# A change to a kernel

A Trainium2 kernel in raw Bass. Each change is traced through the code before it is run; then its result is given, and at the end why.

## The inputs

The reference program's inputs, by name, type and shape:

~~~text
L0_attn_x: float32 [8, 512, 128]
L0_attn_Wq: float32 [128, 128]
L0_attn_bq: float32 [128]
L0_attn_Wk: float32 [128, 128]
L0_attn_bk: float32 [128]
L0_attn_Wv: float32 [128, 128]
L0_attn_bv: float32 [128]
L0_attn_Wo: float32 [128, 128]
L0_attn_bo: float32 [128]
L0_ffn_Ws1: float32 [128, 512]
L0_ffn_bs1: float32 [512]
L0_ffn_Ws2: float32 [256, 128]
L0_ffn_bs2: float32 [128]
L0_ffn_We1: float32 [12, 128, 768]
L0_ffn_be1: float32 [12, 768]
L0_ffn_We2: float32 [12, 384, 128]
L0_ffn_be2: float32 [12, 128]
L0_ffn_Wr: float32 [128, 12]
L0_ffn_br: float32 [12]
L1_attn_ln1_g: float32 [128]
L1_attn_ln1_b: float32 [128]
L1_attn_Wq: float32 [128, 1024]
L1_attn_Wk: float32 [128, 1024]
L1_attn_Wv: float32 [128, 1024]
L1_attn_Wo: float32 [1024, 128]
L1_attn_ln2_g: float32 [128]
L1_attn_ln2_b: float32 [128]
L1_attn_Wf1: float32 [128, 512]
L1_attn_Wf2: float32 [512, 128]
L1_ffn_W_fc: float32 [512, 128]
L1_ffn_ln_w: float32 [512]
L1_ffn_ln_b: float32 [512]
L1_ffn_W_proj: float32 [128, 512]
L2_attn_keys: float32 [1, 512, 128]
L2_attn_values: float32 [1, 512, 128]
L2_attn_Wq_w: float32 [128, 128]
L2_attn_Wq_b: float32 [128]
L2_attn_Wk_w: float32 [128, 128]
L2_attn_Wk_b: float32 [128]
L2_attn_Wv_w: float32 [128, 128]
L2_attn_Wv_b: float32 [128]
L2_ffn_gate_w: float32 [12, 128]
L2_ffn_expert_bias: float32 [12]
L2_ffn_w1: float32 [8, 256, 128]
L2_ffn_w2: float32 [8, 128, 256]
L3_attn_w_qkv: float32 [128, 384]
L3_attn_b_qkv: float32 [384]
L3_attn_a_q: float32 [8, 16]
L3_attn_b_q: float32 [16, 8]
L3_attn_a_v: float32 [8, 16]
L3_attn_b_v: float32 [16, 8]
L3_attn_w_proj: float32 [128, 128]
L3_attn_b_proj: float32 [128]
L3_ffn_w_freq_real: float32 [128, 128]
L3_ffn_w_freq_imag: float32 [128, 128]
L3_ffn_bias: float32 [128]
~~~

## The kernel

This version passes the check below. Parts that the changes do not touch are left out, as marked.

~~~python
from contextlib import ExitStack
import concourse.bass as bass
import numpy as np
from concourse import mybir
F32 = mybir.dt.float32
BF16 = mybir.dt.bfloat16
U32 = mybir.dt.uint32
ALU = mybir.AluOpType
ACT = mybir.ActivationFunctionType
AX = mybir.AxisListType
P = 128
B = 8
T = 512
NT = T // P
H = 16
HD = P // H
GH = 4
NG = H // GH
LN_EPS = 1e-5
MASKED = -1e30
DECAY_ROWS = 4
PARTS = 3
MAX_ROW = 96
class Flag:
    def __init__(self, sem, per, lead=1, first=0):
        self.sem, self.per, self.lead, self.first = sem, per, lead, first
    def upto(self, turn, k):
        return turn * self.per + (self.lead * self.per + k)
    def wait(self, engine, turn, k=None):
        engine.wait_ge(self.sem, self.upto(turn, self.per if k is None else k))
class Chain:
    def __init__(self, signal, engine, turn):
        self.flag, self.engine, self.turn, self.n = signal, engine, turn, 0
# ... lines 34 to 37 left out
    def wait(self):
        self.flag.wait(self.engine, self.turn, self.n)
    def end(self):
        assert self.n == self.flag.per, (self.n, self.flag.per)
class Stage:
    def __init__(self, nc, ctx, tag):
        self.nc, self.ctx, self.tag, self.flags, self.sems = nc, ctx, tag, [], []
    def sb(self, name, shape, dt=F32):
        return self.ctx.enter_context(self.nc.sbuf_tensor(f"{self.tag}_{name}", shape, dt))
    def ps(self, name, shape):
        return self.ctx.enter_context(self.nc.psum_tensor(f"{self.tag}_{name}", shape, F32))
# ... lines 49 to 51 left out
    def flag(self, name, per, lead=1, first=0):
        s = Flag(self.sem(name), per, lead, first)
        self.flags.append(s)
        return s
    def credit(self):
        with self.nc.Block() as block:
            @block.sync
            def _(sp):
                for s in self.flags:
                    if s.lead + s.first:
                        sp.sem_inc(s.sem, (s.lead + s.first) * s.per)
# ... lines 63 to 69 left out
def stand(engine, passed):
    engine.sem_inc(passed, 1)
def turns(engine, n):
    return engine.Fori(0, n)
def batch(array, b):
    return array[:, bass.ds(b, 1), :, :].rearrange("p a t d -> p (a t) d")
class Load:
    def __init__(self, m, G, src, normalised=True, affine=None):
# ... lines 78 to 80 left out
        self.psX = m.ps("psX", [P, T])
# ... lines 82 to 85 left out
    def scalar(self, e, b):
        self.turned.wait(e, b - 1)
        self.x_kept.wait(e, b - 1)
        x = batch(self.src, b)
        if not self.normalised:
            e.activation(self.xs[:], x, ACT.Copy).then_inc(self.xs_ready.sem, 1)
            return
        for t in range(NT):
            last = e.activation(self.xs[:, t, :], x[:, t, :], ACT.Identity,
                                scale=self.G.rstd[:, bass.ds(b, 1), t], bias=self.G.shift[:, bass.ds(b, 1), t])
        last.then_inc(self.xs_ready.sem, 1)
    def pool(self, e, b):
        self.xs_ready.wait(e, b)
        e.tensor_copy(batch(self.src, b), self.xs[:]).then_inc(self.x_kept.sem, 1)
# ... lines 100 to 105 left out
    def vector(self, e, b, users):
        self.turned.wait(e, b)
        for s in users:
            s.wait(e, b - 1)
        out, turned = self.xT[:].rearrange("d (p t) -> d t p", t=NT), self.psX[:].rearrange("d (t p) -> d t p", t=NT)
        if self.affine is None:
            e.tensor_copy(out, turned).then_inc(self.xT_ready.sem, 1)
        else:
            gain, offset = self.affine
            e.tensor_scalar(out, turned, gain[:, 0:1], offset[:, 0:1], ALU.mult, ALU.add)\
             .then_inc(self.xT_ready.sem, 1)
# ... lines 117 to 126 left out
    def vector(self, e, b, row):
        self.summed.wait(e, b)
        stand(e, self.passed)
        for t in range(NT):
            last = e.bn_stats(self.stats[:, t, :], row[:, t, :])
        last.then_inc(self.stat.sem, 1)
        self.stat.wait(e, b)
        stand(e, self.passed)
        for t in range(NT):
            last = e.bn_aggr(self.mv[:, t, :], self.stats[:, t, :])
        last.then_inc(self.aggregated.sem, 1)
        self.aggregated.wait(e, b)
        e.tensor_copy(batch(self.G.mv, b), self.mv[:]).then_inc(self.mv_kept.sem, 1)
    def finish(self, e, sem):
        G = self.G
        self.mv_kept.wait(e, B - 1)
        rstd, shift = G.rstd[:, 0:B, :], G.shift[:, 0:B, :]
        e.tensor_scalar(rstd, G.mv[:, 0:B, :, 1], LN_EPS, None, ALU.add).then_inc(sem, 1)
        e.wait_ge(sem, 1)
        e.tensor_tensor(rstd, rstd, G.minus_half[:, 0:B, :], ALU.pow).then_inc(sem, 1)
        e.wait_ge(sem, 2)
        e.tensor_tensor(shift, G.mv[:, 0:B, :, 0], rstd, ALU.mult).then_inc(sem, 1)
        e.wait_ge(sem, 3)
        e.tensor_scalar(shift, shift, -1.0, None, ALU.mult).then_inc(sem, 1)
        e.wait_ge(sem, 4)
class Globals:
    pass
def setup(nc, ctx, a):
    G = Globals()
    m = Stage(nc, ctx, "g")
    G.X = m.sb("X", [P, B + 1, NT, P])
    G.X1 = m.sb("X1", [P, B + 1, NT, P])
    G.mv = m.sb("mv", [P, B + 1, NT, 2])
    G.rstd = m.sb("rstd", [P, B + 1, NT])
    G.shift = m.sb("shift", [P, B + 1, NT])
    G.minus_half = m.sb("minus_half", [P, B + 1, NT])
    G.ident = m.sb("ident", [P, P])
    G.identb = m.sb("identb", [P, P], BF16)
    loaded, filled = m.sem("loaded"), m.sem("filled")
    with nc.Block() as block:
        @block.sync
        def _(sp):
            sp.dma_start(G.ident[:], a["c_ident"]).then_inc(loaded, 16)
            sp.dma_start(G.X[:, 0:B, :, :], a["L0_attn_x"].rearrange("b (p t) d -> p b t d", t=NT)).then_inc(loaded, 16)
            sp.wait_ge(loaded, 32)
        @block.gpsimd
        def _(pool):
            pool.memset(G.rstd[:], 1.0)
            pool.memset(G.X[:, B, :, :], 0.0)
            pool.memset(G.X1[:, B, :, :], 0.0)
            pool.memset(G.mv[:, B, :, :], 0.0)
            pool.memset(G.shift[:], 0.0)
            pool.memset(G.minus_half[:], -0.5).then_inc(filled, 1)
        @block.vector
        def _(dve):
            dve.wait_ge(loaded, 32)
            dve.tensor_copy(G.identb[:], G.ident[:]).then_inc(filled, 1)
    return G
def project(nc, G, tag, src, n, q=None, k=None, v=None, normalised=True):
    with ExitStack() as ctx:
        m = Stage(nc, ctx, tag)
        load = Load(m, G, src, normalised)
        sides = [s for s in (q, k) if s]
        loaded, prepared = m.sem("loaded"), m.sem("prepared")
        nload = 0
        for i, s in enumerate(sides):
            s["W"] = m.sb(f"W{i}", [P, P])
            s["bias"] = m.sb(f"bias{i}", [P, 1])
            s["sbias"] = m.sb(f"sbias{i}", [P, 1])
# ... lines 196 to 202 stand in the diff
            s["mixed"] = m.flag(f"mixed{i}", 1)
            s["full_ready"] = m.flag(f"full_ready{i}", 1)
# ... lines 205 to 212 stand in the diff
            bvc = m.sb("bvc", [P, 1])
            psV = m.ps("psV", [P, NT, P])
            vraw = m.sb("vraw", [P, T]) if v["mix"] else None
            v_projected = m.flag("v_projected", 1)
            v_raw_ready = m.flag("v_raw_ready", 1)
            v_mixed = m.flag("v_mixed", 1)
            v_added = m.flag("v_added", 1)
            v_ready = m.flag("v_ready", 1)
# ... lines 221 to 226 stand in the diff
                for s in sides:
                    sp.dma_start(s["W"][:], s["w"]).then_inc(loaded, 16)
                    sp.dma_start(s["bias"][:], s["b"].rearrange("(p a) -> p a", a=1)).then_inc(loaded, 16)
                if v:
                    sp.dma_start(Wv[:], v["w"]).then_inc(loaded, 16)
# ... lines 232 to 245 stand in the diff
            def _(act):
                act.preload_act_table(ACT.Identity)
# ... lines 248 to 254 stand in the diff
                        act.activation(vraw[:], psV[:].rearrange("p t d -> p (t d)"), ACT.Identity,
                                       bias=bvc[:, 0:1]).then_inc(v_raw_ready.sem, 1)
                    for s in sides:
                        if s["mix"] is not None:
                            s["projected"].wait(act, b)
                            s["mixed"].wait(act, b - 1)
                            act.activation(s["raw"][:], s["ps"][:], ACT.Identity,
                                           bias=s["bias"][:, 0:1]).then_inc(s["raw_ready"].sem, 1)
                            s["mixed"].wait(act, b)
                            kw = dict(scale=s["scale"])
                        else:
                            s["projected"].wait(act, b)
# ... lines 267 to 290 stand in the diff
                        pe.matmul(s["ps"][:], s["W"][:], xT[:], start=True, stop=True)\
                          .then_inc(s["projected"].sem, 1)
                    if v:
                        v_added.wait(pe, b - 1)
                        if v["mix"] is None:
                            for t in range(NT):
                                last = pe.matmul(psV[:, t, :], xT[:, t * P:(t + 1) * P], Wv[:],
                                                 start=True, stop=True)
                            last.then_inc(v_projected.sem, 1)
                        else:
                            pe.matmul(psV[:].rearrange("p t d -> p (t d)"), Wv[:], xT[:], start=True, stop=True)\
                              .then_inc(v_projected.sem, 1)
                            v_raw_ready.wait(pe, b)
                            for t in range(NT):
                                last = pe.matmul(psV[:, t, :], vraw[:, t * P:(t + 1) * P], v["mix"][:],
                                                 start=True, stop=True)
                            last.then_inc(v_mixed.sem, 1)
                    for s in sides:
                        if s["mix"] is not None:
                            s["raw_ready"].wait(pe, b)
# ... lines 311 to 316 stand in the diff
                for s in sides:
                    dve.tensor_scalar(s["sbias"][:], s["bias"][:], s["scale"], None, ALU.mult)\
                       .then_inc(prepared, 1)
# ... lines 320 to 326 stand in the diff
                        if v["mix"] is None:
                            dve.tensor_tensor(out, psV[:], bv[:].unsqueeze(1).broadcast_to([P, NT, P]), ALU.add)\
                               .then_inc(v_added.sem, 1)
                        else:
                            dve.tensor_copy(out, psV[:]).then_inc(v_added.sem, 1)
# ... lines 332 to 354 stand in the diff
        m = Stage(nc, ctx, tag)
        KC = 1 if shared_keys else 2
        QS = Stacked(m, "QS", 2).tiles
        KS = Stacked(m, "KS", KC).tiles
        VA = [m.sb(f"VA{i}", [P, NT, H, 32]) for i in range(KC)]
        PT = [m.sb(f"PT{i}", [P, GH, T]) for i in range(2)]
        negmax = [m.sb(f"negmax{i}", [P, GH, NT]) for i in range(2)]
        mrest = m.sb("mrest", [NT * GH, P])
        mparts = m.sb("mparts", [NT * GH, PARTS, P], BF16)
        Osb = m.sb("Osb", [P, T])
        rden = m.sb("rden", [P, NT, GH, 1])
        masks = m.sb("masks", [P, 2, P], BF16)
        psA = [m.ps(f"psA{i}", [P, T]) for i in range(3)]
        psB = [m.ps(f"psB{i}", [P, T]) for i in range(3)]
        psO = m.ps("psO", [P, T])
        psT = m.ps("psT", [P, T])
        queries_in = m.flag("queries_in", 16 * PARTS * PARTS)
        keys_in = m.flag("keys_in", 16 * PARTS * PARTS)
        values_in = m.flag("values_in", 1)
        row_scores = m.flag("row_scores", 16)
        maxed = m.flag("maxed", 16)
        max_turned = m.flag("max_turned", 1)
        max_split = m.flag("max_split", 4)
        max_in = m.flag("max_in", 16 * PARTS)
        col_scores = m.flag("col_scores", 16)
        exped = m.flag("exped", 16)
        weighted = m.flag("weighted", 4, lead=5)
        out_copied = m.flag("out_copied", 1, first=-1)
        out_turned = m.flag("out_turned", 1, lead=2, first=-1)
        out_scaled = m.flag("out_scaled", 2, lead=3, first=-1)
        constant = m.sem("constant")
        cleared = m.sem("cleared")
        m.credit()
        def tokens(t):
            return slice(t * P, (t + 1) * P)
        BANK = [0, 1, 2] * 4 + [0, 1, 0, 2]
        def before(n):
            return max(k for k in range(n - 16, n) if BANK[k % 16] == BANK[n])
        with nc.Block() as block:
            @block.gpsimd
            def _(pool):
                for tile in QS + KS:
                    pool.memset(tile[:], 0.0)
                pool.memset(O[:, B + 1, :, :], 0.0)
                for tile in VA:
                    last = pool.memset(tile[:], 0.0)
                last.then_inc(cleared, 1)
            @block.sync
            def _(sp):
                sp.wait_ge(cleared, 1)
                if causal:
                    for tile in QS:
                        sp.dma_start(tile[0:DECAY_ROWS, :, :], a["c_qdecay"]).then_inc(constant, 16)
                    for tile in KS:
                        sp.dma_start(tile[0:DECAY_ROWS, :, :], a["c_kdecay"]).then_inc(constant, 16)
# ... lines 410 to 412 left out
            def _(dve):
                dve.wait_ge(cleared, 1)
                for tile in KS:
                    dve.memset(tile[MAX_ROW:MAX_ROW + PARTS, :, :], 1.0)
                for tile in VA:
                    dve.memset(tile[:, :, :, HD:HD + 1], 1.0)
                dve.memset(psO[:], 1.0)
        def slots(body):
            def walk(engine):
                with engine.Fori(0, B - 2, 2) as b:
                    for i in range(2):
                        body(engine, b + i, i, False, False)
                for i in range(2):
                    body(engine, B - 2 + i, i, i == 1, i == 1)
            return walk
        with nc.Block() as block:
            @block.sync
            def _(sp):
                def load(b, i, first=False):
                    if not first:
                        col_scores.wait(sp, 4 * (b - 2) + 3)
                    for j in range(PARTS):
                        for row, src in stack_rows(qparts, b, True, j):
                            sp.dma_start(QS[i][row:row + HD, :, :], src).then_inc(queries_in.sem, 16)
                        if not shared_keys:
                            for row, src in stack_rows(kparts, b, False, j):
                                sp.dma_start(KS[i][row:row + HD, :, :], src).then_inc(keys_in.sem, 16)
                if shared_keys:
                    for j in range(PARTS):
                        for row, src in stack_rows(kparts, 0, False, j):
                            sp.dma_start(KS[0][row:row + HD, :, :], src).then_inc(keys_in.sem, 16)
                load(0, 0, True)
                def max_rows(b, i, g):
                    for j, steps in enumerate((1, 3, 4)):
                        max_split.wait(sp, 4 * b + g, steps)
                        dst = QS[i][MAX_ROW + j:MAX_ROW + j + 1, GH * g:GH * g + GH, :]
                        sp.dma_start(dst, mparts[:, j, :]).then_inc(max_in.sem, 16)
                def body(sp, b, i, last, _):
                    max_rows(b, i, 0)
                    if not last:
                        load(b + 1, (i + 1) % 2)
                    for g in range(1, NG):
                        max_rows(b, i, g)
                slots(body)(sp)
            @block.gpsimd
            def _(pool):
                if shared_keys:
                    src = Vc[:, 0, :, :].rearrange("p t (h d) -> p t h d", d=HD)
                    pool.tensor_copy(VA[0][:, :, :, 0:HD], src).then_inc(values_in.sem, 1)
                else:
                    def body(pool, b, i, last, _):
                        weighted.wait(pool, 4 * (b - 2) + 3)
                        src = Vc[:, bass.ds(b, 1), :, :].rearrange("p a t (h d) -> p (a t) h d", d=HD)
                        pool.tensor_copy(VA[i][:, :, :, 0:HD], src).then_inc(values_in.sem, 1)
                    slots(body)(pool)
            @block.tensor
            def _(pe):
# ... lines 470 to 535 left out
                def body(pe, b, i, last, _):
                    for g in range(NG):
                        G4 = 4 * b + g
                        ahead = not (last and g >= 2)
                        end = last and g == NG - 1
                        ai, ag = (i, g + 2) if g < 2 else ((i + 1) % 2, g - 2)
                        if g == 2 and ahead:
                            operands(b + 1)
                        if g == 0 and not shared_keys:
                            values_in.wait(pe, b)
                        for u in range(units):
                            if u == 2:
                                turn_out(G4 - 1, end)
                            if u < units - 1:
                                following = (G4, i, g, u + 1)
                            elif not end:
                                following = (G4 + 1, i if g < NG - 1 else (i + 1) % 2, (g + 1) % NG, 0)
                                max_in.wait(pe, G4 + 1)
                            else:
                                following = None
                            for hh in range(GH):
                                if following:
                                    columns(*following, hh)
                                if ahead:
                                    rows(G4 + 2, ai, ag, u, hh)
                                if u == 0 and hh == 1 and not end:
                                    turn_max(G4 + 1, (g + 1) % 2)
                                if hh == 1:
                                    weigh(G4, i, g, u)
                    if last:
                        turn_out(4 * b + 3, True)
                slots(body)(pe)
            @block.scalar
            def _(act):
# ... lines 570 to 573 left out
                def body(act, b, i, last, _):
                    for g in range(NG):
                        G4 = 4 * b + g
                        for u in range(units):
                            N = T - u * P if causal else T
                            weighted.wait(act, G4, u - 1)
                            for hh in range(GH):
                                n = GH * u + hh
                                col_scores.wait(act, G4, n + 1)
                                act.activation(PT[u % 2][:, hh, 0:N], psB[BANK[n]][:, 0:N], ACT.Exp)\
                                   .then_inc(exped.sem, 1)
                                if n == 2:
                                    copy_out(act, G4 - 1)
                    if last:
                        copy_out(act, 4 * b + 3)
                slots(body)(act)
            @block.vector
            def _(dve):
# ... lines 592 to 599 left out
                def split_max(G4, step):
# ... lines 601 to 605 left out
                    else:
                        max_split.wait(dve, G4, step)
                        if step == 1:
                            made = dve.tensor_tensor(mrest[:], rows16, mparts[:, 0, :], ALU.subtract)
                        elif step == 2:
                            made = dve.tensor_copy(mparts[:, 1, :], mrest[:])
                        else:
                            made = dve.tensor_tensor(mparts[:, 2, :], mrest[:], mparts[:, 1, :], ALU.subtract)
                    made.then_inc(max_split.sem, 1)
                def scale_out(b, g, G4, step):
                    turned = psT[:].rearrange("p (t h c) -> p t h c", t=NT, h=GH)
                    if step == 0:
                        out_turned.wait(dve, G4)
                        dve.reciprocal(rden[:], turned[:, :, :, HD:HD + 1]).then_inc(out_scaled.sem, 1)
                    else:
                        out_scaled.wait(dve, G4, 1)
                        dst = O[:, bass.ds(b + 1, 1), :, GH * HD * g:GH * HD * (g + 1)]\
                            .rearrange("p a t (h d) -> p (a t) h d", d=HD)
                        dve.tensor_tensor(dst, turned[:, :, :, 0:HD], rden[:].broadcast_to([P, NT, GH, HD]),
# ... lines 625 to 630 left out
                def body(dve, b, i, last, _):
                    for g in range(NG):
                        G4 = 4 * b + g
                        for n in range(units * GH):
                            if not (last and g >= 2):
                                maximum(G4 + 2, g % 2, n)
                            if 2 <= n < 6 and not (last and g == NG - 1):
                                split_max(G4 + 1, n - 2)
                            if n in (10, 12):
                                scale_out(b if g else b - 1, (g - 1) % NG, G4 - 1, (n - 10) // 2)
                    if last:
                        for step in range(2):
                            scale_out(b, 3, 4 * b + 3, step)
                slots(body)(dve)
def attention_output(nc, G, tag, a, O, w, bias):
    with ExitStack() as ctx:
# ... lines 647 to 651 left out
        psT = m.ps("psT", [P, T])
        psY = m.ps("psY", [P, NT, P])
# ... lines 654 to 663 left out
        with nc.Block() as block:
# ... lines 665 to 671 left out
            def _(pool):
                if w is not None:
                    pool.wait_ge(loaded, 32)
                with turns(pool, B) as b:
# ... lines 676 to 678 left out
                        pool.tensor_tensor(base[:], x, bo[:].unsqueeze(1).broadcast_to([P, NT, P]), ALU.add)\
                            .then_inc(base_ready.sem, 1)
                    else:
                        pool.tensor_tensor(base[:], x, x, ALU.add).then_inc(base_ready.sem, 1)
                post.finish(pool, finished)
            @block.scalar
            def _(act):
                def fetch(b):
                    turned.wait(act, b - 1)
                    act.activation(os_[:], batch(O, b + 1), ACT.Copy).then_inc(copied.sem, 1)
                fetch(0)
                with turns(act, B) as b:
                    fetch(b + 1)
                    if w is not None:
                        projected.wait(act, b - 1)
                        act.activation(oT[:], psT[:], ACT.Copy).then_inc(oT_ready.sem, 1)
            @block.tensor
            def _(pe):
                if w is not None:
                    pe.wait_ge(loaded, 32)
                def turn(b):
                    copied.wait(pe, b)
                    if w is not None:
                        oT_ready.wait(pe, b - 1)
                    else:
                        post.summed.wait(pe, b - 1)
                    for t in range(NT):
                        last = pe.transpose(psT[:, t * P:(t + 1) * P], os_[:, t, :], G.ident[:])
                    last.then_inc(turned.sem, 1)
                turn(0)
                with turns(pe, B) as b:
                    turn(b + 1)
                    if w is not None:
                        post.summed.wait(pe, b - 1)
                        for t in range(NT):
                            last = pe.matmul(psY[:, t, :], oT[:, t:T:NT], W[:], start=True, stop=True)
                        last.then_inc(projected.sem, 1)
            @block.vector
            def _(dve):
                with turns(dve, B) as b:
                    base_ready.wait(dve, b)
                    x = batch(G.X, b)
                    if w is not None:
                        projected.wait(dve, b)
                        dve.tensor_tensor(x, psY[:], base[:], ALU.add).then_inc(post.summed.sem, 1)
                    else:
                        turned.wait(dve, b)
                        dve.tensor_tensor(x, psT[:].rearrange("p (t c) -> p t c", t=NT), base[:], ALU.add)\
                           .then_inc(post.summed.sem, 1)
                    post.vector(dve, b, x)
def attention_stage(nc, G, tag, a, kind):
    scale = float(np.float32(1.0) / np.sqrt(np.float32(HD)))
    with ExitStack() as ctx:
        m = Stage(nc, ctx, tag)
# ... lines 733 to 740 stand in the diff
            v = dict(w=a["L0_attn_Wv"], b=a["L0_attn_bv"], relu=False, mix=None, out=Vc)
            project(nc, G, tag + "p", G.X, B, q, k, v)
            attend(nc, G, tag + "a", a, qparts, kparts, Vc, O, True, False)
            attention_output(nc, G, tag + "o", a, O, a["L0_attn_Wo"], a["L0_attn_bo"])
        elif kind == "cross":
            q = dict(w=a["L2_attn_Wq_w"], b=a["L2_attn_Wq_b"], scale=scale, func=ACT.Relu, mix=None, parts=qparts)
            k = dict(w=a["L2_attn_Wk_w"], b=a["L2_attn_Wk_b"], scale=1.0, func=ACT.Relu, mix=None, parts=kparts)
            v = dict(w=a["L2_attn_Wv_w"], b=a["L2_attn_Wv_b"], relu=True, mix=None, out=Vc)
            KV = m.sb("KV", [P, 3, NT, P])
            spare = m.sem("spare")
            kv_in = m.sem("kv_in")
            ctx.callback(m.retire)
            with nc.Block() as block:
                @block.sync
                def _(sp):
                    for i, name in enumerate(("L2_attn_keys", "L2_attn_values")):
                        sp.dma_start(KV[:, i, :, :], a[name].rearrange("a (p t) d -> p (a t) d", t=NT))\
                          .then_inc(kv_in, 16)
                    sp.wait_ge(kv_in, 32)
                @block.gpsimd
                def _(pool):
                    pool.memset(KV[:, 2, :, :], 0.0).then_inc(spare, 1)
            project(nc, G, tag + "k", KV[:, 0:2, :, :], 1, k=k, normalised=False)
            project(nc, G, tag + "v", KV[:, 1:3, :, :], 1, v=v, normalised=False)
            project(nc, G, tag + "p", G.X, B, q=q)
            attend(nc, G, tag + "a", a, qparts, kparts, Vc, O, False, True)
            attention_output(nc, G, tag + "o", a, O, None, None)
        else:
            mixes = lora(nc, G, m, a)
            ctx.callback(m.retire)
            q = dict(w=a["L3_wq"], b=a["L3_bq"], scale=scale, func=ACT.Identity, mix=mixes[0], parts=qparts)
            k = dict(w=a["L3_wk"], b=a["L3_bk"], scale=1.0, func=ACT.Identity, mix=None, parts=kparts)
            v = dict(w=a["L3_wv"], b=a["L3_bv"], relu=False, mix=mixes[1], out=Vc)
            project(nc, G, tag + "p", G.X, B, q, k, v)
            attend(nc, G, tag + "a", a, qparts, kparts, Vc, O, False, False)
            attention_output(nc, G, tag + "o", a, O, a["L3_attn_w_proj"], a["L3_attn_b_proj"])
def lora(nc, G, m, a):
    LORA_SCALE = 2.0
    R = 16
    A = [m.sb(f"A{i}", [R, P]) for i in range(2)]
    Bm = [m.sb(f"B{i}", [R, P]) for i in range(2)]
    blocks = m.sb("blocks", [P, P])
    out = [m.sb(f"mix{i}", [P, P]) for i in range(2)]
    loaded, made, masked, added = m.sem("l_in"), m.sem("l_mm"), m.sem("l_mask"), m.sem("l_add")
    with ExitStack() as ctx:
        ps = [ctx.enter_context(nc.psum_tensor(f"{m.tag}_psL{i}", [P, T], F32)) for i in range(2)]
        with nc.Block() as block:
            @block.sync
            def _(sp):
                sp.dma_start(blocks[:], a["c_blocks"]).then_inc(loaded, 16)
                for i, side in enumerate("qv"):
                    sp.dma_start(A[i][:].rearrange("r (h d) -> r h d", h=H),
                                 a[f"L3_a{side}T"].unsqueeze(1).broadcast_to([R, H, HD])).then_inc(loaded, 16)
                    sp.dma_start(Bm[i][:].rearrange("r (h d) -> r h d", h=H),
                                 a[f"L3_attn_b_{side}"].unsqueeze(1).broadcast_to([R, H, HD])).then_inc(loaded, 16)
                sp.wait_ge(loaded, 80)
            @block.tensor
            def _(pe):
                pe.wait_ge(loaded, 80)
                for i in range(2):
                    pe.matmul(ps[i][:, 0:P], A[i][:], Bm[i][:], start=True, stop=True).then_inc(made, 1)
            @block.vector
            def _(dve):
                dve.wait_ge(loaded, 80)
                for i in range(2):
                    dve.wait_ge(made, i + 1)
                    dve.scalar_tensor_tensor(out=out[i][:], in0=ps[i][:, 0:P], scalar=LORA_SCALE, in1=blocks[:],
# ... lines 808 to 811 left out
def expert_stage(nc, G, tag, a, gated):
# ... lines 813 to 822 left out
    with ExitStack() as ctx:
        m = Stage(nc, ctx, tag)
        load, post = Load(m, G, G.X), Post(m, G)
# ... lines 826 to 849 left out
        psa = [m.ps(f"psa{i}", [P, T]) for i in range(2)]
        psg = [m.ps(f"psg{i}", [P, T]) for i in range(2)]
        psY = [m.ps(f"psY{i}", [P, NT, P]) for i in range(2)]
        psR = m.ps("psR", [P, T])
# ... lines 854 to 870 left out
        with nc.Block() as block:
# ... lines 872 to 897 left out
            def _(act):
# ... lines 899 to 901 left out
                with turns(act, B) as b:
                    for n, (x, c) in enumerate(chunks):
# ... lines 904 to 910 left out
                        else:
                            yielded.wait(act, b, max(x - 1, 0))
                            ps = (psa + psg)[n % 4]
                            act.activation(act_[x % 2][:, c, :], ps[:], ACT.Silu).then_inc(activated.sem, 1)
# ... lines 915 to 921 left out
            def _(pool):
                pool.memset(w[:], 1.0).then_inc(ones, 1)
                load.pool(pool, 0)
                with turns(pool, B) as b:
# ... lines 926 to 928 left out
            def _(pe):
# ... lines 930 to 956 left out
                with turns(pe, B) as b:
# ... lines 958 to 979 left out
            def _(dve):
                dve.wait_ge(small_in, nsmall)
                dve.wait_ge(ones, 1)
                def rank(b):
# ... lines 984 to 998 left out
                    c.step(dve.tensor_tensor(margin[:], top[:, :, 0], top[:, :, 1], ALU.subtract))
# ... lines 1000 to 1002 left out
                def route(b):
# ... lines 1004 to 1008 left out
                    for i, half in enumerate((0.5, -0.5)):
                        dve.tensor_scalar(share[:, i, :], th[:, :, 0], half, 0.5, ALU.mult, ALU.add)
                    for i in range(2):
                        last = dve.tensor_tensor(hit[:, i, :, :], iota[:].unsqueeze(1).broadcast_to([P, NT, E]),
# ... lines 1013 to 1029 left out
                def add(b, x):
# ... lines 1031 to 1034 left out
                    for t in range(NT):
                        if e == E:
                            last = dve.tensor_copy(acc[:, t, :], psY[x % 2][:, t, :])
                        else:
                            last = dve.scalar_tensor_tensor(out=acc[:, t, :], in0=psY[x % 2][:, t, :],
# ... lines 1040 to 1043 left out
                with turns(dve, B) as b:
# ... lines 1045 to 1083 left out
def restat(nc, G, tag):
    with ExitStack() as ctx:
# ... lines 1086 to 1089 left out
        with nc.Block() as block:
            @block.scalar
            def _(act):
                act.preload_act_table(ACT.Identity)
                with turns(act, B) as b:
                    x = batch(G.X, b)
                    for t in range(NT):
                        last = act.activation(x[:, t, :], x[:, t, :], ACT.Identity,
                                              scale=G.rstd[:, bass.ds(b, 1), t], bias=G.shift[:, bass.ds(b, 1), t])
                    last.then_inc(post.summed.sem, 1)
            @block.vector
            def _(dve):
                with turns(dve, B) as b:
# ... lines 1103 to 1106 left out
def linear_attention_stage(nc, G, tag, a):
    restat(nc, G, tag + "s")
    DH, PAIRS, W_ = 64, 8, 65
    EPS_DEN = 1e-6
    with ExitStack() as ctx:
        m = Stage(nc, ctx, tag)
        gain, offset = m.sb("gain", [P, 1]), m.sb("offset", [P, 1])
        load, post = Load(m, G, G.X, affine=(gain, offset)), Post(m, G)
# ... lines 1115 to 1117 left out
        VA = m.sb("VA", [P, NT, H, W_])
# ... lines 1119 to 1128 left out
        psQ, psK = m.ps("psQ", [P, T]), m.ps("psK", [P, T])
        psA = [m.ps(f"psA{i}", [P, T]) for i in range(2)]
        psN = [m.ps(f"psN{i}", [P, T]) for i in range(2)]
        psM = m.ps("psM", [P, T])
# ... lines 1133 to 1150 left out
        with nc.Block() as block:
# ... lines 1152 to 1163 left out
            def _(pool):
# ... lines 1165 to 1168 left out
                with turns(pool, B) as b:
# ... lines 1170 to 1173 left out
            def _(pe):
# ... lines 1175 to 1205 left out
                def numerators(b, r, half):
                    if half == 0:
                        masked.wait(pe, b, 2 * r + 2)
                    state_copied.wait(pe, b, 3 * r + (1 if half == 0 else 3))
                    n = 2 * r + half
                    divided.wait(pe, b, 3 * (n - 1))
                    for i in range(2):
                        c = 2 * half + i
                        for h in range(2):
                            out = psN[half][:, (2 * i + h) * W_:(2 * i + h + 1) * W_]
# ... lines 1216 to 1221 left out
                with turns(pe, B) as b:
# ... lines 1223 to 1264 left out
            def _(act):
                act.preload_act_table(ACT.Exp)
                act.wait_ge(cleared, 1)
                with turns(act, B) as b:
# ... lines 1269 to 1279 left out
                    def features(r):
                        for i, ps in enumerate((psQ, psK)):
                            qk_made.wait(act, b, 2 * r + i + 1)
                            phi.wait(act, b, 3 * r - (1 if i == 0 else 0))
                            act.activation(ex[i][:], ps[:], ACT.Exp).then_inc(qk_exped.sem, 1)
                            act.activation(re[i][:], ps[:], ACT.Relu).then_inc(qk_exped.sem, 1)
# ... lines 1286 to 1307 left out
            def _(dve):
                dve.wait_ge(loaded, 112)
                dve.wait_ge(cleared, 1)
                with turns(dve, B) as b:
# ... lines 1312 to 1332 left out
                    def divide(r, half):
                        n = 2 * r + half
# ... lines 1335 to 1337 left out
                        ps = psN[half][:, 0:4 * W_].rearrange("p (q w) -> p q w", w=W_)
                        dve.tensor_scalar(den[half][:], ps[:, :, DH:W_], EPS_DEN, None, ALU.max)\
                           .then_inc(divided.sem, 1)
                        divided.wait(dve, b, 3 * n + 1)
                        dve.reciprocal(den[half][:], den[half][:]).then_inc(divided.sem, 1)
                        divided.wait(dve, b, 3 * n + 2)
                        dst = o[:, 2 * half:2 * half + 2, r * P:(r + 1) * P].rearrange("p c (h d) -> p c h d", h=2)
                        num = psN[half][:, 0:4 * W_].rearrange("p (c h w) -> p c h w", c=2, h=2)
                        d4 = den[half][:].rearrange("p (c h) a -> p c h a", c=2)
                        dve.tensor_tensor(dst, num[:, :, :, 0:DH], d4.broadcast_to([P, 2, 2, DH]), ALU.mult)\
# ... lines 1348 to 1362 left out
def gelu_stage(nc, G, tag, a):
    C = 4
    with ExitStack() as ctx:
        m = Stage(nc, ctx, tag)
        gain, offset = m.sb("gain", [P, 1]), m.sb("offset", [P, 1])
        load, post = Load(m, G, G.X1, affine=(gain, offset)), Post(m, G)
# ... lines 1369 to 1371 left out
        psH = [m.ps(f"psH{i}", [P, T]) for i in range(2)]
        psY = m.ps("psY", [P, NT, P])
# ... lines 1374 to 1379 left out
        with nc.Block() as block:
# ... lines 1381 to 1389 left out
            def _(act):
                act.preload_act_table(ACT.Gelu)
                load.scalar(act, 0)
                with turns(act, B) as b:
# ... lines 1394 to 1399 left out
            def _(pool):
                pool.sem_inc(load.x_kept.sem, 1)
                with turns(pool, B) as b:
# ... lines 1403 to 1408 left out
            def _(pe):
                pe.wait_ge(loaded, 64)
                load.tensor(pe, 0)
                with turns(pe, B) as b:
# ... lines 1413 to 1426 left out
            def _(dve):
                dve.wait_ge(loaded, 64)
                load.vector(dve, 0, [hidden])
                with turns(dve, B) as b:
# ... lines 1431 to 1436 left out
def ternary_stage(nc, G, tag, a):
    C, F = 4, 512
    with ExitStack() as ctx:
        m = Stage(nc, ctx, tag)
        load, post = Load(m, G, G.X), Post(m, G)
        Wfc, Wp = m.sb("Wfc", [P, F]), m.sb("Wp", [P, F])
        above, below = m.sb("above", [P, F]), m.sb("below", [P, F])
        size, half = m.sb("size", [P, 2]), m.sb("half", [P, 2, 2])
# ... lines 1445 to 1450 left out
        psH = [m.ps(f"psH{i}", [P, F]) for i in range(2)]
        psT = [m.ps(f"psT{i}", [P, T]) for i in range(2)]
        psY = m.ps("psY", [P, NT, P])
# ... lines 1454 to 1465 left out
        with nc.Block() as block:
# ... lines 1467 to 1475 left out
            def _(dve):
# ... lines 1477 to 1482 left out
                dve.tensor_scalar(half[:, 0, :], psY[:, 0, 0:2], 1.0 / (P * F), 1e-6, ALU.mult, ALU.add)\
                   .then_inc(prep, 1)
                dve.wait_ge(prep, 1)
                dve.tensor_scalar(half[:, 1, :], half[:, 0, :], -0.5, None, ALU.mult).then_inc(prep, 1)
                dve.wait_ge(prep, 2)
                dve.tensor_scalar(half[:, 0, :], half[:, 0, :], 0.5, None, ALU.mult).then_inc(prep, 1)
                dve.wait_ge(prep, 3)
                for i, w in enumerate((Wfc, Wp)):
                    dve.wait_ge(prep, 3 + 3 * i)
                    dve.tensor_scalar(above[:], w[:], half[:, 0, i:i + 1], None, ALU.is_gt).then_inc(prep, 1)
                    dve.tensor_scalar(below[:], w[:], half[:, 1, i:i + 1], None, ALU.is_lt).then_inc(prep, 1)
                    dve.wait_ge(prep, 5 + 3 * i)
                    dve.tensor_tensor(w[:], above[:], below[:], ALU.subtract).then_inc(prep, 1)
# ... lines 1496 to 1499 left out
        with nc.Block() as block:
            @block.scalar
            def _(act):
                act.preload_act_table(ACT.Gelu)
                load.scalar(act, 0)
                with turns(act, B) as b:
# ... lines 1506 to 1515 left out
            def _(pool):
                load.pool(pool, 0)
                with turns(pool, B) as b:
# ... lines 1519 to 1534 left out
            def _(pe):
                load.tensor(pe, 0)
                with turns(pe, B) as b:
# ... lines 1538 to 1558 left out
            def _(dve):
                load.vector(dve, 0, [hidden])
                with turns(dve, B) as b:
# ... lines 1562 to 1582 left out
def fourier_stage(nc, G, tag, a):
    with ExitStack() as ctx:
        m = Stage(nc, ctx, tag)
        load, post = Load(m, G, G.X), Post(m, G)
# ... lines 1587 to 1591 left out
        psM = m.ps("psM", [P, 3, P])
        psY = m.ps("psY", [P, NT, P])
# ... lines 1594 to 1597 left out
        with nc.Block() as block:
            @block.sync
            def _(sp):
                for dst, n in ((Wr, "L3_ffn_w_freq_real"), (Wi, "L3_ffn_w_freq_imag"), (Cc, "c_cos"), (Ss, "c_sin")):
                    sp.dma_start(dst[:], a[n]).then_inc(loaded, 16)
# ... lines 1603 to 1627 left out
        with nc.Block() as block:
            @block.scalar
            def _(act):
                act.preload_act_table(ACT.Identity)
                load.scalar(act, 0)
                with turns(act, B) as b:
                    load.scalar(act, b + 1)
            @block.gpsimd
            def _(pool):
                with turns(pool, B) as b:
# ... lines 1638 to 1645 left out
            def _(pe):
                load.tensor(pe, 0)
                with turns(pe, B) as b:
# ... lines 1649 to 1655 left out
            def _(dve):
                load.vector(dve, 0, [projected])
                with turns(dve, B) as b:
# ... lines 1659 to 1664 left out
def constants():
    i = np.arange(P)
    t = np.arange(T)
    bf = np.dtype("bfloat16") if False else mybir.dt.np(BF16)
# ... lines 1669 to 1672 left out
    rep = lambda x: np.ascontiguousarray(np.broadcast_to(x[:, None, :], (4, H, T))).astype(bf)
    future = np.where(i[None, :] > i[:, None], MASKED, 0.0)
    masks = np.stack([future, future.T], axis=1).astype(bf)
    angle = 2 * np.pi * ((i[:, None] * i[None, :]) % P) / P
    return {
# ... lines 1678 to 1681 left out
        "c_blocks": (i[:, None] // HD == i[None, :] // HD).astype(np.float32),
# ... lines 1683 to 1728 left out
def store(nc, G, out):
    with ExitStack() as ctx:
        m = Stage(nc, ctx, "st")
        y = m.sb("y", [P, B, NT, P])
        ready, stored = m.sem("ready"), m.sem("stored")
        with nc.Block() as block:
            @block.scalar
            def _(act):
                act.preload_act_table(ACT.Identity)
                with turns(act, B) as b:
                    for t in range(NT):
                        last = act.activation(batch(y, b)[:, t, :], batch(G.X, b)[:, t, :], ACT.Identity,
                                              scale=G.rstd[:, bass.ds(b, 1), t], bias=G.shift[:, bass.ds(b, 1), t])
                    last.then_inc(ready, 1)
            @block.sync
            def _(sp):
                dst = out.rearrange("b (p t) d -> b p t d", t=NT)
                with turns(sp, B) as b:
                    sp.wait_ge(ready, b + 1)
                    sp.dma_start(dst[bass.ds(b, 1), :, :, :].rearrange("a p t d -> p (a t) d"), batch(y, b))\
                      .then_inc(stored, 16)
                sp.wait_ge(stored, 16 * B)
def kernel(**inputs):
# ... lines 1752 to 1755 left out
    a = {n: nc.dram_tensor(n, v.shape, mybir.dt.from_np(v.dtype), kind="ExternalInput").ap()
         for n, v in arrays.items()}
    out = nc.dram_tensor("out", (B, T, P), F32, kind="ExternalOutput").ap()
    program(nc, a, out)
    return run_bass_kernel_spmd(nc, [arrays], core_ids=[0]).results[0]["out"]
~~~

## The check

Each version is built for the chip and then run in the instruction-level simulator with its race detector on. The run must end, and the outputs must be finite and agree with the reference within bounds. A version can fail by a data race, a semaphore race, a deadlock, NaN or inf, wrong values, a read of memory that it has not written, or a refusal by the build. The simulator fills memory that was never written with NaN and refuses most reads of bytes that still belong to an earlier tile.

## Change 1, to the kernel above

~~~diff
--- before.py
+++ after.py
@@ -196,7 +196,7 @@
             s["full"] = m.sb(f"full{i}", [P, T])
             s["raw"] = m.sb(f"raw{i}", [P, T]) if s["mix"] else None
             s["rest"] = m.sb(f"rest{i}", [P, T])
-            s["bf"] = m.sb(f"bf{i}", [P, PARTS, T], BF16)
+            s["bf"] = [m.sb(f"bf{i}{c}", [P, PARTS, T], BF16) for c in range(2)]
             s["ps"] = m.ps(f"ps{i}", [P, T])
             s["projected"] = m.flag(f"projected{i}", 1)
             s["raw_ready"] = m.flag(f"raw_ready{i}", 1)
@@ -205,8 +205,8 @@
             s["high_ready"] = m.flag(f"high_ready{i}", 1)
             s["rest_ready"] = m.flag(f"rest_ready{i}", 1)
             s["mid_ready"] = m.flag(f"mid_ready{i}", 1)
-            s["low_ready"] = m.flag(f"low_ready{i}", 1)
-            s["stored"] = m.flag(f"stored{i}", 16 * PARTS)
+            s["low_ready"] = m.flag(f"low_ready{i}", 1, lead=2)
+            s["stored"] = m.flag(f"stored{i}", 16, lead=2)
         if v:
             Wv = m.sb("Wv", [P, P])
             bv = m.sb("bv", [P, P])
@@ -221,6 +221,13 @@
         m.credit()
         xT, xT_users = load.xT, [s["projected"] for s in sides] + ([v_projected] if v else [])
         nload = 32 * len(sides) + (48 if v else 0)
+        def batches(engine, body):
+            if n == 1:
+                body(engine, 0, 0)
+                return
+            with engine.Fori(0, n - 1, 2) as b:
+                for i in range(2):
+                    body(engine, b + i, i)
         with nc.Block() as block:
             @block.sync
             def _(sp):
@@ -232,14 +239,14 @@
                     row = v["b"].rearrange("(a n) -> a n", a=1)
                     sp.dma_start(bv[:], row.broadcast_to([P, P])).then_inc(loaded, 16)
                     sp.dma_start(bvc[:], v["b"].rearrange("(p a) -> p a", a=1)).then_inc(loaded, 16)
-                with turns(sp, n) as b:
+                def body(sp, b, i):
                     for s in sides:
                         s["high_ready"].wait(sp, b)
                         s["mid_ready"].wait(sp, b)
                         s["low_ready"].wait(sp, b)
-                        for j in range(PARTS):
-                            dst = s["parts"][bass.ds(b, 1), j, :, :, :].rearrange("a d h n -> h (a d) n")
-                            sp.dma_start(dst, s["bf"][:, j, :]).then_inc(s["stored"].sem, 16)
+                        dst = s["parts"][bass.ds(b, 1), :, :, :, :].rearrange("a h d j n -> (a h d) j n")
+                        sp.dma_start(dst, s["bf"][i][:]).then_inc(s["stored"].sem, 16)
+                batches(sp, body)
                 for s in sides:
                     s["stored"].wait(sp, n - 1)
             @block.scalar
@@ -248,7 +255,8 @@
                 act.wait_ge(loaded, nload)
                 act.wait_ge(prepared, max(len(sides), 1))
                 load.scalar(act, 0)
-                with turns(act, n) as b:
+                def body(act, b, i):
+                    load.scalar(act, b + 1)
                     if v and v["mix"] is not None:
                         v_projected.wait(act, b)
                         v_mixed.wait(act, b - 1)
@@ -267,24 +275,26 @@
                             kw = dict(scale=s["scale"], bias=s["sbias"][:, 0:1])
                         s["rest_ready"].wait(act, b - 1)
                         act.activation(s["full"][:], s["ps"][:], s["func"], **kw).then_inc(s["full_ready"].sem, 1)
-                        s["stored"].wait(act, b - 1)
-                        act.activation(s["bf"][:, 0, :], s["ps"][:], s["func"], **kw).then_inc(s["high_ready"].sem, 1)
-                    load.scalar(act, b + 1)
+                        s["stored"].wait(act, b - 2)
+                        act.activation(s["bf"][i][:, 0, :], s["ps"][:], s["func"], **kw)\
+                           .then_inc(s["high_ready"].sem, 1)
+                batches(act, body)
             @block.gpsimd
             def _(pool):
                 load.pool(pool, 0)
-                with turns(pool, n) as b:
+                def body(pool, b, i):
+                    load.pool(pool, b + 1)
                     for s in sides:
                         s["mid_ready"].wait(pool, b)
-                        s["stored"].wait(pool, b - 1)
-                        pool.tensor_tensor(s["bf"][:, 2, :], s["rest"][:], s["bf"][:, 1, :],
+                        s["stored"].wait(pool, b - 2)
+                        pool.tensor_tensor(s["bf"][i][:, 2, :], s["rest"][:], s["bf"][i][:, 1, :],
                                            ALU.subtract).then_inc(s["low_ready"].sem, 1)
-                    load.pool(pool, b + 1)
+                batches(pool, body)
             @block.tensor
             def _(pe):
                 pe.wait_ge(loaded, nload)
                 load.tensor(pe, 0)
-                with turns(pe, n) as b:
+                def body(pe, b, i):
                     load.xT_ready.wait(pe, b)
                     for s in sides:
                         s["high_ready"].wait(pe, b - 1)
@@ -311,6 +321,7 @@
                             pe.matmul(s["ps"][:], s["mix"][:], s["raw"][:], start=True, stop=True)\
                               .then_inc(s["mixed"].sem, 1)
                     load.tensor(pe, b + 1)
+                batches(pe, body)
             @block.vector
             def _(dve):
                 dve.wait_ge(loaded, nload)
@@ -320,7 +331,7 @@
                 if not sides:
                     dve.sem_inc(prepared, 1)
                 load.vector(dve, 0, xT_users)
-                with turns(dve, n) as b:
+                def body(dve, b, i):
                     if v:
                         (v_projected if v["mix"] is None else v_mixed).wait(dve, b)
                         out = batch(v["out"], b)
@@ -332,23 +343,24 @@
                         if v["relu"]:
                             v_added.wait(dve, b)
                             dve.tensor_scalar(out, out, 0.0, None, ALU.max).then_inc(v_ready.sem, 1)
+                    load.vector(dve, b + 1, xT_users)
                     for s in sides:
                         s["full_ready"].wait(dve, b)
                         s["high_ready"].wait(dve, b)
                         s["low_ready"].wait(dve, b - 1)
-                        dve.tensor_tensor(s["rest"][:], s["full"][:], s["bf"][:, 0, :], ALU.subtract)\
+                        dve.tensor_tensor(s["rest"][:], s["full"][:], s["bf"][i][:, 0, :], ALU.subtract)\
                            .then_inc(s["rest_ready"].sem, 1)
                         s["rest_ready"].wait(dve, b)
-                        s["stored"].wait(dve, b - 1)
-                        dve.tensor_copy(s["bf"][:, 1, :], s["rest"][:]).then_inc(s["mid_ready"].sem, 1)
-                    load.vector(dve, b + 1, xT_users)
+                        s["stored"].wait(dve, b - 2)
+                        dve.tensor_copy(s["bf"][i][:, 1, :], s["rest"][:]).then_inc(s["mid_ready"].sem, 1)
+                batches(dve, body)
 class Stacked:
     def __init__(self, m, name, copies):
         self.tiles = [m.sb(f"{name}{i}", [P, H, T], BF16) for i in range(copies)]
 def stack_rows(parts, b, query, j):
     if query:
-        return [(DECAY_ROWS + 24 * j + HD * i, parts[b, j, :, :, :]) for i in range(PARTS)]
-    return [(DECAY_ROWS + 24 * j + HD * i, parts[b, i, :, :, :]) for i in range(PARTS)]
+        return [(DECAY_ROWS + 24 * j + HD * i, parts[b, :, :, j, :].rearrange("h d n -> d h n")) for i in range(PARTS)]
+    return [(DECAY_ROWS + 24 * j + HD * i, parts[b, :, :, i, :].rearrange("h d n -> d h n")) for i in range(PARTS)]
 def attend(nc, G, tag, a, qparts, kparts, Vc, O, causal, shared_keys):
     units = NT
     with ExitStack() as ctx:
@@ -733,8 +745,8 @@
         one = kind == "cross"
         O = m.sb("O", [P, B + 2, NT, P])
         Vc = m.sb("Vc", [P, 1 if one else B, NT, P])
-        qparts = nc.dram_tensor(f"{tag}_qparts", [B, PARTS, HD, H, T], BF16, kind="Internal").ap()
-        kparts = nc.dram_tensor(f"{tag}_kparts", [1 if one else B, PARTS, HD, H, T], BF16, kind="Internal").ap()
+        qparts = nc.dram_tensor(f"{tag}_qparts", [B, H, HD, PARTS, T], BF16, kind="Internal").ap()
+        kparts = nc.dram_tensor(f"{tag}_kparts", [1 if one else B, H, HD, PARTS, T], BF16, kind="Internal").ap()
         if kind == "decay":
             q = dict(w=a["L0_attn_Wq"], b=a["L0_attn_bq"], scale=scale, func=ACT.Identity, mix=None, parts=qparts)
             k = dict(w=a["L0_attn_Wk"], b=a["L0_attn_bk"], scale=1.0, func=ACT.Identity, mix=None, parts=kparts)
~~~

### Trace

1. Hunks in order.
 - `s["bf"]` becomes two BF16 tiles `[P, PARTS, T]` per side.
 - `low_ready` gets lead 2. `stored` goes from per 48, lead 1 to per 16, lead 2.
 - `batches` replaces `turns`, with a Python slot `i`.
 - SP issues one DMA per side and batch instead of three.
 - ACT and Pool move their `load(b + 1)` to the body's start and wait `stored` at `b - 2`. PE changes only its loop form.
 - DVE moves `load.vector(b + 1)` ahead of the split and also waits `stored` at `b - 2`.
 - `stack_rows` and the DRAM shapes change to `[B, H, HD, PARTS, T]`.

2. Does `batches` cover every batch? For n = 8, `Fori(0, 7, 2)` gives b = 0, 2, 4, 6, and the inner loop makes 0..7. Slot i equals b mod 2. For n = 1, `body(engine, 0, 0)` runs once. All five engines use it, so trips agree.

3. Space: one bf tile is 3 * 512 * 2 = 3072 bytes per partition, so two sides add 6 KiB. G.X and G.X1 are 18 KiB each, O is 20 KiB and Vc 16 KiB, leaving ample room in the project scope. PSUM is untouched.

4. DRAM layout. The write is `"a h d j n -> (a h d) j n"`, shape [128, 3, 512], from `s["bf"][i][:]` of [128, 3, 512]. Dim 0 of the SBUF side is the partition. Partition 8h+d goes to (h, d); strides HD*3*T for h and 3*T for d merge. The old form `h (a d) n` walked the same partition order. The read is `parts[b, :, :, j, :]`, [16, 8, 512], rearranged to [8, 16, 512], which matches `QS[i][row:row + HD, :, :]`. Query planes still choose j and key planes i, so the values keep their places. The innermost runs are 512 contiguous elements, and descriptor counts are far below 65,535 per engine.

5. `low_ready` with lead 2: credit is 2, and `wait(b)` asks b + 3, which is 2 plus b + 1 increments. DVE's `wait(b - 1)` asks b + 2, the state after batch b-1. At b = 0 it asks 2, the credit. The extra lead shifts both sides alike; no weakening.

6. Do the moved loads deadlock? ACT in turn b starts with `load.scalar(b + 1)`, waiting `turned` b and `x_kept` b.
 - `turned` b comes from PE at the end of turn b-1, which, where a side has a `mix`, needs `raw_ready` b-1 from ACT's turn b-1.
 - `x_kept` b comes from Pool at the start of turn b-1.
 - Pool turn b waits `xs_ready` b+1, given by ACT at the start of turn b.
 - DVE in turn b waits `turned` b+1, from PE at the end of turn b. PE there needs projections and mix inputs of turn b, plus `high_ready` b-1. The visible ACT work for these needs `rest_ready` b-2, already supplied by DVE in turn b-2, and earlier stores, which SP issues.
 The body of `load.tensor` is left out and unchanged. Every visible edge points to an earlier item. At b = 7 the load is of batch 8, the spare row filled in `setup`; for n = 1 it is batch 1 of the three-slot `KV`, as before.

7. Reuse of bf rows inside the compute engines. ACT rewrites row 0 of slot 0 at b = 2 after `rest_ready` 1, so DVE's read at b = 0 has finished. DVE rewrites row 1 at b = 2 after `low_ready` 1, so Pool's read at b = 0 is over. `rest` is rewritten at b+1 after `low_ready` b. These close; only the DMA's read remains.

8. `stored` by hand. Credit is 2 * 16 = 32. `wait(b - 2)` asks 16(b - 2) + 32 + 16 = 16b + 16.
 - b = 0: 16, met by credit.
 - b = 1: 32, met by credit.
 - b = 2: 48, meant to say that DMA 0 has ended.
 - b = 7: 128, meant for DMA 5.
 - End: `wait(n - 1)` asks 16*7 + 48 = 160 = 32 + 8*16, the full total, unambiguous.

9. Can another increment meet 48? SP issues DMA 0, then at b = 1 waits only `high_ready`, `mid_ready` and `low_ready` of batch 1. Those producers waited `stored` at -1, satisfied by the credit, so nothing waits for DMA 0. DMA 1 is issued on the same queue with the same `s["stored"].sem` while DMA 0 may be in flight. The Trainium skill's DMA page says completion is not FIFO per issuing engine, and that two DMAs in flight sharing one semaphore can let a wait for the first pass on increments from the second; it asks for one semaphore per in-flight slot. Here 32 plus 16 from DMA 1, or a mixture of both, reaches 48 with DMA 0 unfinished.

10. Was this present before? Formerly each batch's three DMAs added 48, and the producers of batch b waited `stored` b-1, whose threshold was the sum of everything issued. The next batch could not be issued until that was reached. Changing to `b - 2` opens two batches on one count.

11. Consequence: ACT `activation(s["bf"][0][:, 0, :])` at b = 2 can overwrite bytes DMA 0 still reads. DVE's `tensor_copy` and Pool's `tensor_tensor` wait on the same number. The same pattern holds at b = 7: 128 is meant for DMA 5 while DMA 6 may be in flight. The two sides have separate semaphores, so they do not mix. For n = 1 no second DMA exists. The first use is the decay stage's project with n = 8.

12. Weighing: loop coverage, layout, reuse by compute engines and progress all hold on the printed lines. The fault is the shared `stored` semaphore: its thresholds can be met by either of two unordered DMAs. The ambiguous wait is met first; a data race on `bf` is its consequence. The forecast is a semaphore race at the batch-2 wait, with some doubt about whether the detector treats DMAs of one queue as ordered.

Verdict before the run: it fails with a semaphore race (chance of passing: 20 in 100).

### Result

The version failed with a semaphore race.

~~~text
SemaphoreRace: SP (I-165) increments semaphore 116:A0p_stored0 from 48 to 64 and is not ordered after Activation (I-266)'s wait for it >= 48, which can be met by SP (I-149) (incremented it to 48) and also by this update: on hardware the wait may pass after either.
~~~

## Trying a fix

Step 9 found it. On `A0p_stored0`, SP's I-149 brings DMA 0's count to 48 and I-165, DMA 1, brings 64; Activation's I-266 asks 48. A repair can give each slot of each side its own count, keeping two batches in flight.

~~~diff
--- before.py
+++ after.py
@@ -207,5 +207,5 @@
             s["mid_ready"] = m.flag(f"mid_ready{i}", 1)
             s["low_ready"] = m.flag(f"low_ready{i}", 1, lead=2)
-            s["stored"] = m.flag(f"stored{i}", 16, lead=2)
+            s["stored"] = [m.flag(f"stored{i}{c}", 8, lead=2) for c in range(2)]
         if v:
             Wv = m.sb("Wv", [P, P])
@@ -246,8 +246,9 @@
                         s["low_ready"].wait(sp, b)
                         dst = s["parts"][bass.ds(b, 1), :, :, :, :].rearrange("a h d j n -> (a h d) j n")
-                        sp.dma_start(dst, s["bf"][i][:]).then_inc(s["stored"].sem, 16)
+                        sp.dma_start(dst, s["bf"][i][:]).then_inc(s["stored"][i].sem, 16)
                 batches(sp, body)
                 for s in sides:
-                    s["stored"].wait(sp, n - 1)
+                    for i in range(min(n, 2)):
+                        s["stored"][i].wait(sp, max(n - 1, 1))
             @block.scalar
             def _(act):
@@ -276,5 +277,5 @@
                         s["rest_ready"].wait(act, b - 1)
                         act.activation(s["full"][:], s["ps"][:], s["func"], **kw).then_inc(s["full_ready"].sem, 1)
-                        s["stored"].wait(act, b - 2)
+                        s["stored"][i].wait(act, b - 1 - i)
                         act.activation(s["bf"][i][:, 0, :], s["ps"][:], s["func"], **kw)\
                            .then_inc(s["high_ready"].sem, 1)
@@ -287,5 +288,5 @@
                     for s in sides:
                         s["mid_ready"].wait(pool, b)
-                        s["stored"].wait(pool, b - 2)
+                        s["stored"][i].wait(pool, b - 1 - i)
                         pool.tensor_tensor(s["bf"][i][:, 2, :], s["rest"][:], s["bf"][i][:, 1, :],
                                            ALU.subtract).then_inc(s["low_ready"].sem, 1)
@@ -352,5 +353,5 @@
                            .then_inc(s["rest_ready"].sem, 1)
                         s["rest_ready"].wait(dve, b)
-                        s["stored"].wait(dve, b - 2)
+                        s["stored"][i].wait(dve, b - 1 - i)
                         dve.tensor_copy(s["bf"][i][:, 1, :], s["rest"][:]).then_inc(s["mid_ready"].sem, 1)
                 batches(dve, body)
~~~

Each slot's credit is 16 and its wait asks 8(b - i) + 16: 16 at its first use, 32 at its second. The next DMA on that slot follows all three producers' waits. The end asks 80 for n = 8 and 32 for n = 1, the full totals. The risks are the extra semaphores and a fault in the new DRAM reads, which the first failure may have hidden; both look small. Chance of passing: 84 in 100.

The patched version passed the check.

The run confirms that the two batches' DMAs no longer meet on one count, and that the credits of 16 and the final waits of 80 and 32 let the program end; the patched version was not run on a chip. The patch cures the fault. Each side uses one more semaphore; two batches may still be in flight, and no part of the change is given up. The moved loads and the new layout passed only together with it, so neither is proven alone.

## Why change 1 failed

The rule that decides the case is on the Trainium skill's DMA page: completion is not FIFO per issuing engine, and a wait for one DMA can pass on increments of a second in flight on the same semaphore. An increment that a wait did not count, but that could fill the count in place of one it did, is safe only if it is ordered after that wait or after the increments that the wait counted; batch 1's DMA was ordered after neither. Before the change, the wait at `b - 1` asked for all that had been issued, 48 per batch, before the next batch's DMAs. A chip could overwrite `bf` while it is still being read (not run).

The trace in hindsight. The forecast was right, and steps 8 and 9 decided it. Step 6 says that for n = 1 the load of batch 1 is "batch 1 of the three-slot `KV`"; the sources are two-slot slices, so batch 1 is `KV` slot 1 for `k` and slot 2 for `v`. Step 6 also rested on the left-out `load.tensor`. Of the two ways that step 9 gives to reach 48, only the mixture leaves DMA 0 unfinished on a chip: both DMAs cover 128 partitions and so use all 16 engines, and on each engine DMA 1's increment lands after DMA 0's work there. Some engines can post both increments while another has posted none, and that is enough for the early pass. The patched version keeps the moved loads, the `low_ready` lead and the new layout, and passed with them, so none of them hid a second fault that this check finds. The result also settles step 12's doubt for this wait: the detector does not take the increments of these two DMAs issued by SP as landing in order. The `bf` overwrite of step 11 follows from the same wait; the message does not name it.

To carry over. When a DMA buffer is doubled and its completion wait moves from `b - 1` to `b - 2`, check whether the next DMA's increments are ordered after that wait or after the increments that it counts. If they are ordered after neither, give each slot its own semaphore, or add such an order and lose the overlap.
